# Reworked stage schedule of the two-layer kernel: lead and placement of the softmax maxima, start-up order, late mask turns, and buffer fills moved into the schedule

A Trainium2 kernel in raw Bass, reviewed for correctness before it was run.

## The reference

~~~python
import numpy as np
import jax
import jax.numpy as jnp
def _softmax(x, axis=-1):
    return jax.nn.softmax(x, axis=axis)
def _gelu(x):
    return jax.nn.gelu(x, approximate=True)
def _silu(x):
    return jax.nn.silu(x)
def _sigmoid(x):
    return jax.nn.sigmoid(x)
def _layernorm(x, axis=-1, eps=1e-05):
    m = jnp.mean(x, axis=axis, keepdims=True)
    v = jnp.var(x, axis=axis, keepdims=True)
    return (x - m) / jnp.sqrt(v + eps)
def _scatter_add(tgt, idx, src, axis=0):
    return tgt.at[idx].add(src)
def _segment_sum(src, seg, n):
    return jax.ops.segment_sum(src, seg, n)
kernel_name = 'mk_cond_seq_d2_seqx_r8_4e81e3'
def setup_inputs(seed: int=0):
    np.random.seed(seed)
    _w = jnp.asarray
    def _rec_inputs():
        import jax
        import jax.numpy as jnp
        _rk = jax.random.key(seed)
        x = 1.648e-05 + 1 * jax.random.normal(jax.random.fold_in(_rk, 1), (2, 512, 144), jnp.float32)
        _lenS = 512 - jax.random.randint(jax.random.fold_in(_rk, 7), (2,), 0, max(1, 512 // 4) + 1, jnp.int32)
        _lenS2 = 512 - jax.random.randint(jax.random.fold_in(_rk, 8), (2,), 0, max(1, 512 // 4) + 1, jnp.int32)
        cond_1152 = 0.00914911 + 1.00357 * jax.random.normal(jax.random.fold_in(_rk, 11), (2, 144), jnp.float32)
        return (x, cond_1152)
    x, cond_1152 = _rec_inputs()
    def _L0_cond_setup():
        import jax, jax.numpy as jnp
        import numpy as np
        NUM_HEADS = 16
        NUM_EXPERTS = 4
        TOP_K = 2
        LN_EPS = 1e-06
        def _ln(h):
            mu = jnp.mean(h, axis=-1, keepdims=True)
            var = jnp.var(h, axis=-1, keepdims=True)
            return (h - mu) * jax.lax.rsqrt(var + LN_EPS)
        def _modulate(h, shift, scale):
            return h * (1.0 + scale[:, None, :]) + shift[:, None, :]
        key = jax.random.key(seed)
        ks = jax.random.split(key, 12)
        B, N, C = (8, 128, 144)
        H = 4 * C
        E = NUM_EXPERTS
        s = 0.02
        return {'x': jax.random.normal(ks[0], (B, N, C), jnp.float32), 'c': jax.random.normal(ks[1], (B, C), jnp.float32), 'w_adaln': jax.random.normal(ks[2], (C, 6 * C), jnp.float32) * s, 'b_adaln': jnp.zeros((6 * C,), jnp.float32), 'w_qkv': jax.random.normal(ks[3], (C, 3 * C), jnp.float32) * s, 'b_qkv': jnp.zeros((3 * C,), jnp.float32), 'w_proj': jax.random.normal(ks[4], (C, C), jnp.float32) * s, 'b_proj': jnp.zeros((C,), jnp.float32), 'w_gate': jax.random.normal(ks[5], (C, E), jnp.float32) * s, 'w1': jax.random.normal(ks[6], (E, C, H), jnp.float32) * s, 'b1': jnp.zeros((E, H), jnp.float32), 'w2': jax.random.normal(ks[7], (E, H, C), jnp.float32) * s, 'b2': jnp.zeros((E, C), jnp.float32)}
    _L0_cond_all = _L0_cond_setup()
    _L0_cond_in = {k: v for k, v in _L0_cond_all.items() if k in ('w_adaln', 'b_adaln', 'w_qkv', 'b_qkv', 'w_proj', 'b_proj', 'w_gate', 'w1', 'b1', 'w2', 'b2')}
    del _L0_cond_all
    def _L1_cond_setup():
        import jax, jax.numpy as jnp
        import numpy as np
        B, N, D = (8, 128, 144)
        H = 16
        HD = D // H
        HID = 4 * D
        EPS = 1e-06
        def _ln(x):
            mu = jnp.mean(x, axis=-1, keepdims=True)
            var = jnp.mean(jnp.square(x - mu), axis=-1, keepdims=True)
            return (x - mu) * jax.lax.rsqrt(var + EPS)
        def _modulate(x, shift, scale):
            return x * (1.0 + scale[:, None, :]) + shift[:, None, :]
        def _attn(x, w_qkv, b_qkv, w_proj, b_proj):
            b, n, d = x.shape
            qkv = (x @ w_qkv + b_qkv).reshape(b, n, 3, H, HD)
            q = qkv[:, :, 0].transpose(0, 2, 1, 3)
            k = qkv[:, :, 1].transpose(0, 2, 1, 3)
            v = qkv[:, :, 2].transpose(0, 2, 1, 3)
            scores = jnp.einsum('bhnd,bhmd->bhnm', q, k) * HD ** (-0.5)
            attn = jax.nn.softmax(scores, axis=-1)
            out = jnp.einsum('bhnm,bhmd->bhnd', attn, v)
            out = out.transpose(0, 2, 1, 3).reshape(b, n, d)
            return out @ w_proj + b_proj
        key = jax.random.key(seed)
        ks = jax.random.split(key, 12)
        s = 0.02
        return {'x': jax.random.normal(ks[0], (B, N, D), jnp.float32), 't_emb': jax.random.normal(ks[1], (B, D), jnp.float32), 'w_qkv': jax.random.normal(ks[2], (D, 3 * D), jnp.float32) * s, 'b_qkv': jax.random.normal(ks[3], (3 * D,), jnp.float32) * s, 'w_proj': jax.random.normal(ks[4], (D, D), jnp.float32) * s, 'b_proj': jax.random.normal(ks[5], (D,), jnp.float32) * s, 'w_fc1': jax.random.normal(ks[6], (D, HID), jnp.float32) * s, 'b_fc1': jax.random.normal(ks[7], (HID,), jnp.float32) * s, 'w_fc2': jax.random.normal(ks[8], (HID, D), jnp.float32) * s, 'b_fc2': jax.random.normal(ks[9], (D,), jnp.float32) * s, 'w_ada': jax.random.normal(ks[10], (D, 6 * D), jnp.float32) * s, 'b_ada': jax.random.normal(ks[11], (6 * D,), jnp.float32) * s}
    _L1_cond_all = _L1_cond_setup()
    _L1_cond_in = {k: v for k, v in _L1_cond_all.items() if k in ('w_qkv', 'b_qkv', 'w_proj', 'b_proj', 'w_fc1', 'b_fc1', 'w_fc2', 'b_fc2', 'w_ada', 'b_ada')}
    del _L1_cond_all
    return {'x': x, 'cond_1152': cond_1152, 'L0_cond_w_adaln': _L0_cond_in['w_adaln'], 'L0_cond_b_adaln': _L0_cond_in['b_adaln'], 'L0_cond_w_qkv': _L0_cond_in['w_qkv'], 'L0_cond_b_qkv': _L0_cond_in['b_qkv'], 'L0_cond_w_proj': _L0_cond_in['w_proj'], 'L0_cond_b_proj': _L0_cond_in['b_proj'], 'L0_cond_w_gate': _L0_cond_in['w_gate'], 'L0_cond_w1': _L0_cond_in['w1'], 'L0_cond_b1': _L0_cond_in['b1'], 'L0_cond_w2': _L0_cond_in['w2'], 'L0_cond_b2': _L0_cond_in['b2'], 'L1_cond_w_qkv': _L1_cond_in['w_qkv'], 'L1_cond_b_qkv': _L1_cond_in['b_qkv'], 'L1_cond_w_proj': _L1_cond_in['w_proj'], 'L1_cond_b_proj': _L1_cond_in['b_proj'], 'L1_cond_w_fc1': _L1_cond_in['w_fc1'], 'L1_cond_b_fc1': _L1_cond_in['b_fc1'], 'L1_cond_w_fc2': _L1_cond_in['w_fc2'], 'L1_cond_b_fc2': _L1_cond_in['b_fc2'], 'L1_cond_w_ada': _L1_cond_in['w_ada'], 'L1_cond_b_ada': _L1_cond_in['b_ada']}
def reference(x, cond_1152, L0_cond_w_adaln, L0_cond_b_adaln, L0_cond_w_qkv, L0_cond_b_qkv, L0_cond_w_proj, L0_cond_b_proj, L0_cond_w_gate, L0_cond_w1, L0_cond_b1, L0_cond_w2, L0_cond_b2, L1_cond_w_qkv, L1_cond_b_qkv, L1_cond_w_proj, L1_cond_b_proj, L1_cond_w_fc1, L1_cond_b_fc1, L1_cond_w_fc2, L1_cond_b_fc2, L1_cond_w_ada, L1_cond_b_ada):
    import jax
    import jax.numpy as jnp
    def _L0_cond_ref(x, c, w_adaln, b_adaln, w_qkv, b_qkv, w_proj, b_proj, w_gate, w1, b1, w2, b2):
        import jax, jax.numpy as jnp
        import numpy as np
        NUM_HEADS = 16
        NUM_EXPERTS = 4
        TOP_K = 2
        LN_EPS = 1e-06
        def _ln(h):
            mu = jnp.mean(h, axis=-1, keepdims=True)
            var = jnp.var(h, axis=-1, keepdims=True)
            return (h - mu) * jax.lax.rsqrt(var + LN_EPS)
        def _modulate(h, shift, scale):
            return h * (1.0 + scale[:, None, :]) + shift[:, None, :]
        B, N, C = x.shape
        nh = NUM_HEADS
        hd = C // nh
        mod = jax.nn.silu(c) @ w_adaln + b_adaln
        sh_msa, sc_msa, g_msa, sh_mlp, sc_mlp, g_mlp = jnp.split(mod, 6, axis=-1)
        h = _modulate(_ln(x), sh_msa, sc_msa)
        qkv = (h @ w_qkv + b_qkv).reshape(B, N, 3, nh, hd).transpose(2, 0, 3, 1, 4)
        q, k, v = (qkv[0], qkv[1], qkv[2])
        attn = jax.nn.softmax(jnp.einsum('bhqd,bhkd->bhqk', q, k) * hd ** (-0.5), axis=-1)
        o = jnp.einsum('bhqk,bhkd->bhqd', attn, v).transpose(0, 2, 1, 3).reshape(B, N, C)
        o = o @ w_proj + b_proj
        x = x + g_msa[:, None, :] * o
        xn = _modulate(_ln(x), sh_mlp, sc_mlp)
        xf = xn.reshape(-1, C)
        gate_logits = xf @ w_gate
        topk_logits, topk_idx = jax.lax.top_k(gate_logits, TOP_K)
        gates = jax.nn.softmax(topk_logits, axis=-1)
        cw = jnp.sum(jax.nn.one_hot(topk_idx, NUM_EXPERTS, dtype=xf.dtype) * gates[..., None], axis=1)
        hmid = jax.nn.gelu(jnp.einsum('tc,ech->eth', xf, w1) + b1[:, None, :], approximate=True)
        eo = jnp.einsum('eth,ehc->etc', hmid, w2) + b2[:, None, :]
        moe = jnp.einsum('te,etc->tc', cw, eo).reshape(B, N, C)
        return x + g_mlp[:, None, :] * moe
    def _L1_cond_ref(x, t_emb, w_qkv, b_qkv, w_proj, b_proj, w_fc1, b_fc1, w_fc2, b_fc2, w_ada, b_ada):
        import jax, jax.numpy as jnp
        import numpy as np
        B, N, D = (8, 128, 144)
        H = 16
        HD = D // H
        HID = 4 * D
        EPS = 1e-06
        def _ln(x):
            mu = jnp.mean(x, axis=-1, keepdims=True)
            var = jnp.mean(jnp.square(x - mu), axis=-1, keepdims=True)
            return (x - mu) * jax.lax.rsqrt(var + EPS)
        def _modulate(x, shift, scale):
            return x * (1.0 + scale[:, None, :]) + shift[:, None, :]
        def _attn(x, w_qkv, b_qkv, w_proj, b_proj):
            b, n, d = x.shape
            qkv = (x @ w_qkv + b_qkv).reshape(b, n, 3, H, HD)
            q = qkv[:, :, 0].transpose(0, 2, 1, 3)
            k = qkv[:, :, 1].transpose(0, 2, 1, 3)
            v = qkv[:, :, 2].transpose(0, 2, 1, 3)
            scores = jnp.einsum('bhnd,bhmd->bhnm', q, k) * HD ** (-0.5)
            attn = jax.nn.softmax(scores, axis=-1)
            out = jnp.einsum('bhnm,bhmd->bhnd', attn, v)
            out = out.transpose(0, 2, 1, 3).reshape(b, n, d)
            return out @ w_proj + b_proj
        ada = jax.nn.silu(t_emb) @ w_ada + b_ada
        shift_a, scale_a, gate_a, shift_f, scale_f, gate_f = jnp.split(ada, 6, axis=-1)
        x = x + gate_a[:, None, :] * _attn(_modulate(_ln(x), shift_a, scale_a), w_qkv, b_qkv, w_proj, b_proj)
        h = _modulate(_ln(x), shift_f, scale_f)
        h = jax.nn.gelu(h @ w_fc1 + b_fc1, approximate=True) @ w_fc2 + b_fc2
        return x + gate_f[:, None, :] * h
    x = _L0_cond_ref(x, cond_1152, L0_cond_w_adaln, L0_cond_b_adaln, L0_cond_w_qkv, L0_cond_b_qkv, L0_cond_w_proj, L0_cond_b_proj, L0_cond_w_gate, L0_cond_w1, L0_cond_b1, L0_cond_w2, L0_cond_b2)
    x = _L1_cond_ref(x, cond_1152, L1_cond_w_qkv, L1_cond_b_qkv, L1_cond_w_proj, L1_cond_b_proj, L1_cond_w_fc1, L1_cond_b_fc1, L1_cond_w_fc2, L1_cond_b_fc2, L1_cond_w_ada, L1_cond_b_ada)
    return x
_drawn_inputs = setup_inputs
def setup_inputs(seed=0):
    import zlib
    import numpy as np
    out = dict(_drawn_inputs(seed))
    spreads = {'L0_cond_b_adaln': (0.0, 0.543),
     'L0_cond_b_qkv': (0.0, 0.8),
     'L0_cond_b_proj': (0.0, 0.436),
     'L0_cond_b1': (0.0, 0.8),
     'L0_cond_b2': (0.0, 0.707)}
    factors = {'cond_1152': 2.848,
     'L0_cond_w_adaln': 3.024,
     'L0_cond_w_qkv': 8.0,
     'L0_cond_w_proj': 8.0,
     'L0_cond_w_gate': 5.685,
     'L0_cond_w1': 7.248,
     'L0_cond_w2': 6.61,
     'L1_cond_w_qkv': 8.0,
     'L1_cond_b_qkv': 8.0,
     'L1_cond_w_proj': 8.0,
     'L1_cond_b_proj': 57.674,
     'L1_cond_w_fc1': 6.724,
     'L1_cond_b_fc1': 26.282,
     'L1_cond_w_fc2': 6.51,
     'L1_cond_b_fc2': 63.759,
     'L1_cond_w_ada': 5.663,
     'L1_cond_b_ada': 8.0}
    for name, (base, spread) in spreads.items():
        noise = np.random.default_rng([zlib.crc32(name.encode()), seed]).standard_normal(out[name].shape)
        drawn = base * np.exp(spread * noise) if base else spread * noise
        out[name] = jnp.asarray(drawn.astype(out[name].dtype))
    for name, factor in factors.items():
        out[name] = (out[name] * factor).astype(out[name].dtype)
    return out
~~~

## The kernel before

This version passed the check below.

Parts that the change does not touch are left out, as marked.

~~~python
from contextlib import ExitStack
import concourse.bass as bass
from concourse import mybir
F32 = mybir.dt.float32
BF16 = mybir.dt.bfloat16
I32 = mybir.dt.int32
ALU = mybir.AluOpType
ACT = mybir.ActivationFunctionType
AX = mybir.AxisListType
P = 128
B, N, C = 2, 512, 144
NT = N // P
NH, HD = 16, 9
NP = NH // 2
CR = C - P
E, HID = 4, 4 * C
CH = E * HID // P
E2 = E // 2
CHH = CH // 2
CH1 = -(-HID // P)
L = 2
EPS = 1e-6
SCALE = HD ** -0.5
PARTS = 3
PAIRS = 6
PROWS = PAIRS * HD
MPARTS = 2
SROWS = PROWS + MPARTS
HALF = 64
QRUNS = ((0, 0, 3), (1, 3, 2), (2, 5, 1))
KRUNS = ((0, 3), (3, 2), (5, 1))
G = 4
HG = NH // G
OW = 32
LEAD = 14
STACK = {0: ((0, 2), (16, 1), (32, 0)), 1: ((49, 1), (65, 0)), 2: ((82, 0),)}
BIAS_ROWS = (48, 81, 98)
ROWS = 99
MASK1, MASK2 = 49, 82
WCOLS = {}
_at = 0
for _name, _n in (("qkv0", 3 * C), ("proj0", C), ("gate", E), ("w1", E * HID),
                  ("qkv1", 3 * C), ("proj1", C), ("fc1", HID)):
    WCOLS[_name] = (_at, _n)
    _at += _n
WN = _at
UNITS = NP * NT
GU = 2 * NT
SLOTS = [(g, k) for g in range(HG) for k in range(NT)]
def qk(l, b):
    return [("qk", l, b, c) for c in (2, 0, 1)]
def v(l, b):
    return [("v", l, b, k) for k in range(NT // 2)]
class Order:
    def __init__(self):
        self.s = []
        self.unit = 0
        self.behind = []
        self.pending = None
    def add(self, *stages):
        self.s += stages
    def maxima(self, count):
        for _ in range(count):
            u = self.unit
            self.unit += 1
            self.add(("max", u))
            self.turn_maxima()
            if u % GU == GU - 1:
                m = u // GU
                self.behind = [[("msplit", m, 0)], [("msplit", m, 1), ("mturn", m)]]
    def turn_maxima(self):
        if self.behind:
            self.add(*self.behind.pop(0))
    def slot(self, n, i, units=0):
        g, k = SLOTS[i]
        for half in range(2):
            self.add(("slot", n, g, k, half))
            self.turn_maxima()
            self.maxima(units // 2)
        self.sums()
        self.pending = (n, g, k)
    def sums(self):
        if self.pending is None:
            return
        n, g, k = self.pending
        self.pending = None
        self.add(("sum", n, g, k))
        if k == NT - 1:
            self.add(("ocopy", n, g))
        if k == 0 and g:
            self.add(("oturn", n, g - 1))
    def sums_end(self, n):
        self.sums()
        self.add(("oturn", n, HG - 1))
def fc1(b, half, lo, hi):
    return ("fc1", b, half, lo, hi)
def fc2(b, e, j):
    return ("fc2", b, e, j)
def schedule():
    o = Order()
    o.add(("ada", 0, 0), ("ln", 0, 0, 0), ("ada", 0, 1), ("ada", 0, 2), ("turn", 0, 0, "qkv"))
    o.add(*qk(0, 0), *v(0, 0), ("ln", 0, 1, 0), ("turn", 0, 1, "qkv"), ("ada", 1, 0), ("ada", 1, 1))
    o.add(*qk(0, 1), *v(0, 1), ("ada", 1, 2))
    o.maxima(LEAD)
    for i in range(16):
        o.slot(0, i, 2)
    beside = {1: [("osplit", 0, 0)], 2: [("turn", 0, 0, "proj")], 3: [("proj", 0, 0), ("ln", 0, 0, 1)],
              6: [("turn", 0, 0, "mlp")], 7: [("gate", 0)], 8: [fc1(0, 0, 0, 5)], 9: [fc1(0, 0, 5, CHH)],
              10: [fc2(0, 0, 0)], 11: [fc2(0, 0, 1)], 12: [fc2(0, 1, 0)], 13: [fc1(0, 1, 0, 4)],
              14: [fc2(0, 1, 1)], 15: [fc1(0, 1, 4, CHH)]}
    for i in range(16):
        o.slot(1, i, 2 if o.unit < 2 * UNITS else 0)
        if i == 0:
            o.add(("oturn", 0, HG - 1))
        o.add(*beside.get(i, []))
    o.add(fc2(0, 2, 0))
    o.sums_end(1)
    o.add(fc2(0, 2, 1), ("osplit", 0, 1), ("turn", 0, 1, "proj"), fc2(0, 3, 0), ("proj", 0, 1), ("ln", 0, 1, 1),
          fc2(0, 3, 1), ("addmoe", 0), ("turn", 0, 1, "mlp"), ("ln", 1, 0, 0), ("gate", 1))
    o.add(fc1(1, 0, 0, 5), ("turn", 1, 0, "qkv"), *qk(1, 0), fc1(1, 0, 5, CHH), *v(1, 0))
    o.add(fc2(1, 0, 0), fc2(1, 0, 1), fc2(1, 1, 0))
    for stage in (fc1(1, 1, 0, 4), fc2(1, 1, 1), fc1(1, 1, 4, CHH)):
        o.maxima(4)
        o.add(stage)
    o.maxima(2)
    o.add(fc2(1, 2, 0))
    beside = {0: [fc2(1, 2, 1)], 1: [fc2(1, 3, 0)], 2: [fc2(1, 3, 1), ("addmoe", 1), ("ln", 1, 1, 0)],
              7: [("turn", 1, 1, "qkv")], 9: [("qk", 1, 1, 2)], 10: [("qk", 1, 1, 0)], 11: [("qk", 1, 1, 1)],
              12: [("v", 1, 1, 0)], 13: [("v", 1, 1, 1)]}
    for i in range(16):
        o.slot(2, i, 2 if o.unit < 3 * UNITS else 0)
        o.add(*beside.get(i, []))
    o.sums_end(2)
    o.maxima(2)
    o.add(("osplit", 1, 0))
    o.maxima(2)
    o.add(("turn", 1, 0, "proj"))
    o.maxima(2)
    o.add(("proj", 1, 0), ("ln", 1, 0, 1))
    o.maxima(LEAD - 6)
    beside = {1: [("turn", 1, 0, "mlp")], 3: [("mlp1", 0, 0, 3)], 5: [("mlp1", 0, 3, CH1)], 7: [("mlp2", 0, 0)],
              9: [("mlp2", 0, 1)]}
    for i in range(16):
        o.slot(3, i, 2 if o.unit < 4 * UNITS else 0)
        o.add(*beside.get(i, []))
    o.sums_end(3)
    o.add(("osplit", 1, 1), ("turn", 1, 1, "proj"), ("proj", 1, 1), ("ln", 1, 1, 1), ("turn", 1, 1, "mlp"),
          ("mlp1", 1, 0, CH1), ("mlp2", 1, 0), ("mlp2", 1, 1))
    assert o.unit == 4 * UNITS
    return o.s
SCHED = schedule()
LATE0, LATE1 = 10, 6
PIECES = (((0, 2), (2, NP)), ((0, 4), (4, NP)), ((0, 2), (2, NP)), ((0, 4), (4, NP)))
LOADS = 8
def banks_used(stage):
    kind = stage[0]
    if kind == "ada":
        return 0, B if stage[1:] == (0, 0) else 1
    if kind == "turn":
        return 0, 2
    if kind in ("qk", "v", "mturn"):
        return 0, 1
    if kind in ("fc1", "mlp1"):
        return 0, stage[-1] - stage[-2]
    if kind == "slot":
        return 0, 2
    if kind in ("max", "proj"):
        return 2, 0
    if kind in ("oturn", "gate", "fc2", "mlp2"):
        return 1, 0
    return 0, 0
S_AT, T_AT = [0], [0]
for _stage in SCHED:
    _s, _t = banks_used(_stage)
    S_AT.append(S_AT[-1] + _s)
    T_AT.append(T_AT[-1] + _t)
WHERE = {_stage: _i for _i, _stage in enumerate(SCHED)}
assert len(WHERE) == len(SCHED)
def t_end(*stage):
    return T_AT[WHERE[stage] + 1]
def s_end(*stage):
    return S_AT[WHERE[stage] + 1]
def scores_ended(n):
    return t_end("slot", n, HG - 1, NT - 1, 1)
def hidden_parts(e):
    lo, parts = (e % E2) * HID, []
    while lo < (e % E2 + 1) * HID:
        hi = min((lo // P + 1) * P, (e % E2 + 1) * HID)
        parts.append((lo // P, lo % P, lo % P + hi - lo))
        lo = hi
    return parts
def hidden_made(i, c):
    for j in range(i - 1, -1, -1):
        if SCHED[j][0] in ("fc1", "mlp1") and SCHED[j][-2] <= c < SCHED[j][-1]:
            return T_AT[j] + c - SCHED[j][-2] + 1
def hidden_read(i, c):
    for j in range(i - 1, -1, -1):
        stage = SCHED[j]
        if stage[0] == "mlp2" and c < CH1 or stage[0] == "fc2" and c in [p[0] for p in hidden_parts(stage[2])]:
            return S_AT[j + 1]
def build(nc, t, out):
    ctx = ExitStack()
    with ctx:
        def sb(name, shape, dt=F32):
            return ctx.enter_context(nc.sbuf_tensor(name, shape, dt))
        def sem(name):
            return ctx.enter_context(nc.semaphore(name))
        S_BANKS = [ctx.enter_context(nc.psum_tensor(f"sbank{i}", [P, 512], F32)) for i in range(3)]
        T_BANKS = [ctx.enter_context(nc.psum_tensor(f"tbank{i}", [P, 512], F32)) for i in range(4)]
        O_BANK = ctx.enter_context(nc.psum_tensor("obank", [P, 512], F32))
        NS, NTB = len(S_BANKS), len(T_BANKS)
        qk_dram = nc.dram_tensor("qk_parts", (B * L, 2, PROWS, NH, N), BF16, kind="Internal").ap()
        mod_dram = nc.dram_tensor("modulation", (L, 3, B, 2, C), F32, kind="Internal").ap()
# ... lines 214 to 249 left out
        Qs = [sb(f"Qs{b}", [P, NP, N], BF16) for b in range(B)]
        Ks = [sb(f"Ks{b}", [P, NP, N], BF16) for b in range(B)]
        Va = [sb(f"Va{b}", [P, NT, NH, OW]) for b in range(B)]
        probs = sb("prob", [P, 2, G, N])
        oT = sb("oT", [P, 2, N])
# ... lines 255 to 313 left out
        def _(sp):
# ... lines 315 to 347 left out
            for i, stage in enumerate(SCHED):
                if stage[0] == "qk":
# ... lines 350 to 365 left out
                    if c == 1:
                        sp.wait_ge(qk_out[n], 12 * 16)
                        if n < B:
                            sp.wait_ge(buf_ready, n + 1)
                        else:
                            sp.wait_ge(t_full, scores_ended(n - B))
# ... lines 372 to 378 left out
                if stage[0] == "ada" and stage[1:] != (0, 0):
                    _, l, part = stage
                    sp.wait_ge(t_free, T_AT[i + 1])
                    sp.dma_start(mod_dram[l, part], mod_row[l, part][:, :, :]).then_inc(mod_out, 16)
                if stage[0] == "slot" and stage[4] == 0 and late:
# ... lines 384 to 388 left out
                if stage[0] == "mturn":
                    m = stage[1]
                    b, hp = m // HG % B, 2 * (m % HG)
                    sp.wait_ge(t_free, T_AT[i + 1])
                    for par in range(2):
                        r = HALF * par + PROWS
# ... lines 395 to 397 left out
        def _(pool):
            G_ = nc.gpsimd
# ... lines 400 to 420 left out
            step = [0]
            def link(ins):
                step[0] += 1
                ins.then_inc(pool_step, 1)
# ... lines 425 to 440 left out
            for m, first in ((mask1, MASK1), (mask2, MASK2)):
                G_.affine_select(out=m[:, :], in_=m[:, :], compare_op=ALU.is_ge, fill=0.0, base=-first,
                                 pattern=[[0, 1]], channel_multiplier=1)
            for m in (ident, identb):
                G_.affine_select(out=m[:, :], in_=m[:, :], compare_op=ALU.not_equal, fill=1.0, base=0,
                                 pattern=[[-1, P]], channel_multiplier=1)
            G_.affine_select(out=before[:, :, :], in_=before[:, :, :], compare_op=ALU.is_gt, fill=0.0, base=0,
                             pattern=[[1, E], [-1, E]], channel_multiplier=0).then_inc(c_ready, 1)
            pool.wait_ge(c_ready, 1)
# ... lines 450 to 456 left out
            pool.wait_ge(qk_split, 6)
            for name, last in (("proj0", "gate"), ("w1", "w1"), ("qkv1", "fc1")):
                a = WCOLS[name][0]
                split_weights(a, sum(WCOLS[last]) - a).then_inc(w_split, 1)
        @block.vector
        def _(dve):
            V = nc.vector
            step = [0]
            def signal(ins):
                step[0] += 1
                ins.then_inc(dve_step, 1)
                return step[0]
            def link(ins):
                dve.wait_ge(dve_step, signal(ins))
            def take(at):
                dve.wait_ge(s_full, at + 1)
                return S_BANKS[at % NS]
            turned = {b: [s for s in SCHED if s[0] == "turn" and s[2] == b] for b in range(B)}
            prepared = [0, 0]
            def natural_free(b):
                if prepared[b]:
                    dve.wait_ge(t_full, t_end(*turned[b][prepared[b] - 1]))
                prepared[b] += 1
            def split_stack(b, src):
                col = {part: [r for rows in STACK.values() for r, q in rows if q == part] for part in range(PARTS)}
                at = {part: [stN[b][:, :, r:r + CR] for r in rows] for part, rows in col.items()}
                left = rest[b][:, :, :]
                done = signal(V.tensor_copy(at[0][0], src))
                yield
                dve.wait_ge(dve_step, done)
                V.tensor_copy(at[0][1], at[0][0]).then_inc(main_ready[b], 1)
                V.tensor_copy(at[0][2], at[0][0])
                done = signal(V.tensor_tensor(left, src, at[0][0], ALU.subtract))
                yield
                dve.wait_ge(dve_step, done)
                done = signal(V.tensor_copy(at[1][0], left))
                yield
                dve.wait_ge(dve_step, done)
                done = signal(V.tensor_copy(at[1][1], at[1][0]))
                yield
                dve.wait_ge(dve_step, done)
                V.tensor_tensor(at[2][0], left, at[1][0], ALU.subtract).then_inc(nat_ready[b], 1)
            def heads_innermost(l):
                a = WCOLS[f"qkv{l}"][0]
                for src, dst in ((wqkv[l][:, :], wqk[l][:, :]), (wstk[:, a:a + 3 * C], wqk_stk[l][:, :])):
                    for w in range(2):
                        heads = src[:, w * C:(w + 1) * C].rearrange("p (i a d) -> p d a i", a=2, d=HD)
                        for par in range(2):
                            to = dst[:, w * P:(w + 1) * P].rearrange("p (d a i) -> p d a i", a=2, i=NP)
                            V.tensor_copy(to[:, :, par], heads[:, 0:HD - 1, par])
                        lo = 2 * P + w * NH
                        ins = V.tensor_copy(dst[:, lo:lo + NH].rearrange("p (a i) -> p a i", a=2),
                                            heads[:, HD - 1])
                ins.then_inc(w_ready, 1)
            def norm(l, b, second):
                shift, scale = 3 * second, 3 * second + 1
                for k in range(NT):
                    ins = V.bn_stats(stats[:, b, k, :], x[:, b, k, :])
                done = signal(ins)
                yield
                dve.wait_ge(dve_step, done)
                for k in range(NT):
                    ins = V.bn_aggr(mv[:, b, k, :], stats[:, b, k, :])
                done = signal(ins)
                yield
                dve.wait_ge(dve_step, done)
                natural_free(b)
                def centre(tiles):
                    for k in tiles:
                        ins = V.scalar_tensor_tensor(hN[b][:, k, :], x[:, b, k, :], mv[:, b, k, 0:1],
                                                     mod[l][:, b, scale, :], ALU.subtract, ALU.mult)
                    return ins
                amid = l or second
                done = signal(V.tensor_scalar(var[:, b, :], mv[:, b, :, 1], EPS, None, ALU.add))
                yield
                dve.wait_ge(dve_step, done)
                r, bits = rs[:, b, :], rs[:, b, :].bitcast(I32)
                done = signal(V.tensor_single_scalar(bits, var[:, b, :].bitcast(I32), 1, ALU.arith_shift_right))
                yield
                dve.wait_ge(dve_step, done)
                done = signal(V.tensor_scalar(bits, bits, -1.0, float(0x5F3759DF), ALU.mult, ALU.add))
                yield
                dve.wait_ge(dve_step, done)
                for newton in range(3):
                    if amid:
                        centre([newton])
                    done = signal(V.tensor_tensor(nw[:, b, 0, :], r, r, ALU.mult))
                    yield
                    dve.wait_ge(dve_step, done)
                    if amid and newton == 1:
                        centre([3])
                    done = signal(V.scalar_tensor_tensor(nw[:, b, 1, :], nw[:, b, 0, :], -0.5, var[:, b, :],
                                                         ALU.mult, ALU.mult))
                    yield
                    dve.wait_ge(dve_step, done)
                    done = signal(V.scalar_tensor_tensor(r, nw[:, b, 1, :], 1.5, r, ALU.add, ALU.mult))
                    yield
                    dve.wait_ge(dve_step, done)
                if not amid:
                    dve.wait_ge(t_free, t_end("ada", 0, 0))
                    done = signal(centre(range(NT)))
                    yield
                    dve.wait_ge(dve_step, done)
                for k in range(NT):
                    ins = V.scalar_tensor_tensor(hN[b][:, k, :], hN[b][:, k, :], rs[:, b, k:k + 1],
                                                 mod[l][:, b, shift, :], ALU.mult, ALU.add)
                done = signal(ins)
                yield
                dve.wait_ge(dve_step, done)
                yield from split_stack(b, hN[b][:, :, P:C])
            beside = []
            def advance():
                while beside:
                    if next(beside[0], "ended") != "ended":
                        return
                    beside.pop(0)
            def finish():
                while beside:
                    advance()
            def gate_rows(l, b, gate):
                return mod[l][:, b, gate, :].unsqueeze(1).to_broadcast([P, NT, C])
            def split_chunk(c, copied):
                rows = (P, P, 2 * NH)[c]
                f, q = qkf[0:rows, c, :], qkp[0:rows, c, :, :]
                dve.wait_ge(t_free, copied)
                done = signal(V.tensor_tensor(f, f, q[:, 0, :], ALU.subtract))
                yield
                dve.wait_ge(dve_step, done)
                done = signal(V.tensor_copy(q[:, 1, :], f))
                yield
                dve.wait_ge(dve_step, done)
                V.tensor_tensor(q[:, 2, :], f, q[:, 1, :], ALU.subtract).then_inc(qk_split, 1)
            def bias_of_experts(b):
                dve.wait_ge(cw_ready, b + 1)
                dve.wait_ge(ld_w[0], 16 * LATE0)
                for e in range(E):
                    for k in range(NT):
                        if e == 0:
                            ins = V.tensor_scalar(y[b][:, k, :], b2bc[:, 0, :], cw[b][:, k, 0:1], None, ALU.mult)
                        else:
                            ins = V.scalar_tensor_tensor(y[b][:, k, :], b2bc[:, e, :], cw[b][:, k, e:e + 1],
                                                         y[b][:, k, :], ALU.mult, ALU.add)
                    done = signal(ins)
                    yield
                    dve.wait_ge(dve_step, done)
            def add_gated(l, b):
                done = signal(V.tensor_tensor(y[b][:, :, :], y[b][:, :, :], gate_rows(l, b, 5), ALU.mult))
                yield
                dve.wait_ge(dve_step, done)
                ins = V.tensor_tensor(x[:, b], x[:, b], y[b][:, :, :], ALU.add)
                if l:
                    ins.then_inc(x_ready, 1)
                    return
                done = signal(ins)
                yield
                dve.wait_ge(dve_step, done)
            for b in range(B):
                for r in BIAS_ROWS:
                    V.memset(stN[b][:, :, r:r + 1], 1.0)
            V.memset(ones[:, :], 1.0)
            V.memset(siluBr[:, :, :], 1.0)
            pair_of_ones = 0x3F803F80
            for b in range(B):
                V.memset(Ks[b][:, :, :].bitcast(I32), pair_of_ones).then_inc(buf_ready, 1)
                link(V.memset(Va[b][:, :, :, :], 0.0))
                V.memset(Va[b][:, :, :, HD:HD + 1], 1.0).then_inc(v_ready[b], 1)
            first_turn = [True]
            for i, stage in enumerate(SCHED):
                kind, s_at = stage[0], S_AT[i]
                if kind == "ada" and stage[1:] == (0, 0):
                    dve.wait_ge(silu_exp, 2)
                    V.tensor_scalar(ex[:, :], ex[:, :], 1.0, None, ALU.add)
                    link(V.tensor_scalar(exr[:, :], exr[:, :], 1.0, None, ALU.add))
                    V.reciprocal(ex[:, :], ex[:, :])
                    link(V.reciprocal(exr[:, :], exr[:, :]))
                    V.tensor_tensor(cT[:, :], cT[:, :], ex[:, :], ALU.mult)
                    link(V.tensor_tensor(cTr[:, :], cTr[:, :], exr[:, :], ALU.mult))
                    for b in range(B):
                        V.tensor_scalar(siluB[:, b, :], ones[:, :], cT[:, b:b + 1], None, ALU.mult)
                        ins = V.tensor_scalar(siluBr[0:CR, b, :], ones[0:CR, :], cTr[:, b:b + 1], None, ALU.mult)
                    ins.then_inc(silu_done, 1)
                elif kind == "ln":
                    _, l, b, second = stage
                    if l == 0 and not second:
                        dve.wait_ge(ld_x[b], 16)
                    for part in range(3):
                        if l or second and part:
                            dve.wait_ge(mod_in[l][part], 16)
                    beside.append(norm(l, b, second))
                elif kind == "turn":
                    finish()
                    if first_turn[0]:
                        first_turn[0] = False
                        dve.wait_ge(ld_qkv, 16)
                        dve.wait_ge(w_split, 1)
                        heads_innermost(0)
                elif kind == "qk":
                    _, l, b, c = stage
                    beside.append(split_chunk(c, T_AT[i + 1]))
                    if l == 0 and b == 0 and c == 1:
                        finish()
                elif kind == "osplit":
                    _, l, b = stage
                    finish()
                    natural_free(b)
                    beside.append(split_stack(b, oN[b][:, :, P:C]))
                    finish()
                elif kind == "proj":
                    _, l, b = stage
                    finish()
                    dve.wait_ge(mod_in[l][1], 16)
                    for i2 in range(2):
                        bank, tiles = take(s_at + i2), slice(2 * i2, 2 * i2 + 2)
                        V.tensor_tensor(attn[:, tiles, :], bank[:, 0:2 * C].rearrange("p (t c) -> p t c", t=2),
                                        gate_rows(l, b, 2)[:, tiles, :], ALU.mult).then_inc(s_free, 1)
                    dve.wait_ge(s_free, s_at + 2)
                    link(V.tensor_tensor(x[:, b], x[:, b], attn[:, :, :], ALU.add))
                elif kind == "gate":
                    b = stage[1]
                    bank = take(s_at)
                    V.tensor_copy(lg[:, :, :], bank[:, 0:NT * E].rearrange("p (t e) -> p t e", e=E))\
                        .then_inc(s_free, 1)
                    dve.wait_ge(s_free, s_at + 1)
                    me = lg[:, :, :].unsqueeze(3).to_broadcast([P, NT, E, E])
                    other = lg[:, :, :].unsqueeze(2).to_broadcast([P, NT, E, E])
                    V.tensor_tensor(cmp[:, 0], other, me, ALU.is_gt)
                    V.tensor_tensor(cmp[:, 1], other, me, ALU.is_equal)
                    link(V.tensor_reduce(gmax[:, :], lg[:, :, :], AX.X, ALU.max))
                    V.tensor_tensor(lg[:, :, :], lg[:, :, :], gmax[:, :].unsqueeze(2).to_broadcast([P, NT, E]),
                                    ALU.subtract).then_inc(logit_ready, 1)
                    early = before[:, :, :].unsqueeze(1).to_broadcast([P, NT, E, E])
                    link(V.tensor_tensor(cmp[:, 1], cmp[:, 1], early, ALU.mult))
                    link(V.tensor_tensor(cmp[:, 0], cmp[:, 0], cmp[:, 1], ALU.add))
                    link(V.tensor_reduce(rank[:, :, :], cmp[:, 0], AX.X, ALU.add))
                    dve.wait_ge(gate_exp, b + 1)
                    link(V.scalar_tensor_tensor(gex[:, :, :], rank[:, :, :], 2.0, gex[:, :, :], ALU.is_lt, ALU.mult))
                    link(V.tensor_reduce(gsum[:, :], gex[:, :, :], AX.X, ALU.add))
                    link(V.reciprocal(gsum[:, :], gsum[:, :]))
                    V.tensor_tensor(cw[b][:, :, :], gex[:, :, :], gsum[:, :].unsqueeze(2).to_broadcast([P, NT, E]),
                                    ALU.mult).then_inc(cw_ready, 1)
                    beside.append(bias_of_experts(b))
                elif kind == "fc1":
                    _, b, half, lo, hi = stage
                    if (b, half, lo) == (0, 1, 0):
                        dve.wait_ge(ld_w[1], 16 * LATE1)
                        dve.wait_ge(w_split, 4)
                        heads_innermost(1)
                elif kind == "fc2":
                    _, b, e, j = stage
                    if (e, j) == (0, 0):
                        finish()
                    elif j == 0:
                        dve.wait_ge(s_free, s_at)
# ... lines 710 to 715 left out
                    for _ in range(6):
                        advance()
                elif kind == "addmoe":
                    b = stage[1]
                    dve.wait_ge(s_free, s_at)
                    beside.append(add_gated(0, b))
                    finish()
                elif kind == "mlp2":
                    _, b, j = stage
# ... lines 725 to 728 left out
                    dve.wait_ge(s_free, s_at + 1)
                    link(V.tensor_tensor(y[b][:, tiles, :], y[b][:, tiles, :], gate_rows(1, b, 5)[:, tiles, :], ALU.mult))
                    V.tensor_tensor(x[:, b, tiles, :], x[:, b, tiles, :], y[b][:, tiles, :], ALU.add)\
                        .then_inc(x_ready, 1)
# ... lines 733 to 744 left out
                elif kind == "sum":
                    for _ in range(2):
                        advance()
                elif kind == "msplit":
                    _, m, second = stage
                    if second:
# ... lines 751 to 753 left out
                    else:
                        if m >= 2:
                            dve.wait_ge(t_full, t_end("mturn", m - 2))
                        dve.wait_ge(s_free, s_end("max", GU * m + GU - 1))
                        V.tensor_copy(mpart[:, m % 2, :, 0, :], nmax[:, m % 2, :, :]).then_inc(m_first, 1)
# ... lines 759 to 770 left out
        def _(act):
            A = nc.scalar
# ... lines 773 to 779 left out
            for i, stage in enumerate(SCHED):
                kind, t_at = stage[0], T_AT[i]
                if kind == "ada":
# ... lines 783 to 787 left out
                    for j in range(B if stage[1:] == (0, 0) else 1):
                        bank = take(t_at + j)
                        for r in range(2):
# ... lines 791 to 794 left out
                            else:
                                ins = A.activation(mod_row[l, part][:, r, :], bank[0:B, cols], ACT.Copy, bias=bias)
                        ins.then_inc(t_free, 1)
                elif kind == "turn":
                    _, l, b, what = stage
                    buf = "b" if what == "mlp" else "a"
                    if l and what == "qkv":
                        act.wait_ge(s_full, s_end("proj", 0, b))
                    bank = take(t_at)
                    A.activation(hT[buf, b][:, :], bank[:, :], ACT.Copy).then_inc(t_free, 1)
                    bank = take(t_at + 1)
                    A.activation(hS[buf, b][:, :], bank[0:ROWS, 0:N // 2].bitcast(BF16), ACT.Copy).then_inc(t_free, 1)
                elif kind == "qk":
                    _, l, b, c = stage
# ... lines 809 to 813 left out
                    A.activation(qkf[0:rows, c, :], bank[0:rows, :], ACT.Copy)
                    A.activation(qkp[0:rows, c, 0, :], bank[0:rows, :], ACT.Copy).then_inc(t_free, 1)
                elif kind == "v":
                    _, l, b, k = stage
                    n = B * l + b
                    if n < B:
                        act.wait_ge(v_ready[n], 1)
                    else:
                        act.wait_ge(p_used, NT * HG * (n - 1))
                    bank = take(t_at)
                    A.activation(Va[b][:, 2 * k:2 * k + 2, :, 0:HD],
                                 bank[:, 0:2 * C].rearrange("p (t h d) -> p t h d", t=2, d=HD),
                                 ACT.Copy).then_inc(t_free, 1)
                elif kind == "gate":
                    b = stage[1]
# ... lines 829 to 832 left out
                elif kind in ("fc1", "mlp1"):
# ... lines 834 to 836 left out
                    for c in range(lo, hi):
# ... lines 838 to 840 left out
                        bank = take(t_at + c - lo)
                        A.activation(hmid[0:rows, c, :], bank[0:rows, :], ACT.Gelu_apprx_tanh).then_inc(t_free, 1)
                elif kind == "slot":
                    _, n, g, k, half = stage
# ... lines 845 to 847 left out
                    for j in range(2):
                        bank = take(t_at + j)
                        A.activation(probs[:, k % 2, 2 * half + j, :], bank[:, :], ACT.Exp, scale=SCALE)\
                            .then_inc(t_free, 1)
                elif kind == "mturn":
                    m = stage[1]
# ... lines 854 to 856 left out
                    A.activation(mT[:, m % 2, :], bank[0:2 * MPARTS * GU, 0:P // 2].bitcast(BF16), ACT.Copy)\
                        .then_inc(t_free, 1)
                elif kind == "ocopy":
                    _, n, g = stage
                    gn = HG * n + g
                    act.wait_ge(p_used, NT * (gn + 1))
                    if gn >= 2:
                        act.wait_ge(s_full, s_end("oturn", (gn - 2) // HG, (gn - 2) % HG))
                    A.activation(oT[:, gn % 2, :], O_BANK[:, :], ACT.Copy).then_inc(o_copied, 1)
            stores = [(s[1], s[2]) for s in SCHED if s[0] == "mlp2"]
# ... lines 867 to 873 left out
        def _(pe):
            M = nc.tensor
# ... lines 876 to 880 left out
            def fill_t(at):
                if at >= NTB:
                    pe.wait_ge(t_free, at - NTB + 1)
                return T_BANKS[at % NTB]
            def stacked(name, lo, hi):
                a, _ = WCOLS[name]
                return wstk[:, a + lo:a + hi]
            for i, stage in enumerate(SCHED):
# ... lines 889 to 918 left out
                elif kind == "qk":
                    _, l, b, c = stage
                    h, s = hT["a", b], hS["a", b]
                    if c == 2:
                        pe.wait_ge(t_free, t_end("turn", l, b, "qkv"))
                        pe.wait_ge(w_ready, 1 + l)
                    lo, cols = c * P, (P, P, 2 * NH)[c]
# ... lines 926 to 929 left out
                elif kind == "v":
                    _, l, b, k2 = stage
                    h, s = hT["a", b], hS["a", b]
                    pe.wait_ge(*((ld_qkv, 16) if l == 0 else (ld_w[1], 16 * LATE1)))
                    bank = fill_t(t_at)
                    for k in range(2):
# ... lines 936 to 941 left out
                elif kind == "proj":
                    _, l, b = stage
                    h, s = hT["a", b], hS["a", b]
                    pe.wait_ge(t_free, t_end("turn", l, b, "proj"))
                    pe.wait_ge(w_split, 2 if l == 0 else 4)
                    pe.wait_ge(ld_w[l], 16 * (LATE1 if l else LATE0))
                    for i2 in range(2):
                        bank = fill_s(s_at + i2)
# ... lines 950 to 955 left out
                elif kind == "gate":
                    b = stage[1]
                    h, s = hT["b", b], hS["b", b]
                    pe.wait_ge(t_free, t_end("turn", 0, b, "mlp"))
                    bank = fill_s(s_at)
                    for k in range(NT):
# ... lines 962 to 965 left out
                elif kind in ("fc1", "mlp1"):
# ... lines 967 to 969 left out
                    first, last = stage[-2:]
                    pe.wait_ge(w_split, 3 if kind == "fc1" else 4)
                    pe.wait_ge(t_free, t_end("turn", 0 if kind == "fc1" else 1, b, "mlp"))
                    for c in range(first, last):
                        rows = P if kind == "fc1" else min(P, HID - c * P)
# ... lines 975 to 979 left out
                elif kind in ("fc2", "mlp2"):
# ... lines 981 to 986 left out
                    for k in range(2):
                        at = slice((2 * j + k) * P, (2 * j + k + 1) * P)
                        for c, lo, hi in parts:
                            if k == 0:
                                pe.wait_ge(t_free, hidden_made(i, c))
                            if kind == "fc2":
                                chunk = CHH * (stage[2] // E2) + c
# ... lines 994 to 1028 left out
                elif kind == "sum":
                    _, n, g, k = stage
                    b, gn = n % B, HG * n + g
                    if k == 0 and gn:
                        pe.wait_ge(o_copied, gn)
                    pe.wait_ge(t_free, t_end("slot", n, g, k, 1))
                    for j in range(G):
                        ins = M.matmul(O_BANK[OW * j:OW * (j + 1), :], Va[b][:, k, G * g + j, :],
# ... lines 1037 to 1047 left out
def kernel(**inputs):
# ... lines 1049 to 1054 left out
    for name, value in inputs.items():
        a = _np.ascontiguousarray(value)
        arrays[f"in_{name}_dram"] = a
        args[name] = nc.dram_tensor(f"in_{name}_dram", a.shape, _mybir.dt.from_np(a.dtype),
                                    kind="ExternalInput").ap()
    out = nc.dram_tensor("out_0_dram", (B, N, C), F32, kind="ExternalOutput").ap()
# ... lines 1061 to 1064 left out
~~~

## The change

The change reorders the static stage list that SP, DVE, ACT and PE walk, so that the Tensor, Vector and Scalar engines wait less on each other. The row maxima run 16 units ahead of the score slots instead of 14, and each group's transpose is held back a few turns so that the split on the Vector engine is ready when the Tensor engine gets there. At start-up the first batch goes straight to its qkv projection: the `Ks`/`Va` fills become `fill` stages and two of the modulation products move later. In the second attention, maxima are taken out of the first eight slots, where the Vector engine is busy with projection, layernorm and gating.

~~~diff
--- before.py
+++ after.py
@@ -31,9 +31,9 @@
 KRUNS = ((0, 3), (3, 2), (5, 1))
 G = 4
 HG = NH // G
 OW = 32
-LEAD = 14
+LEAD = 16
 STACK = {0: ((0, 2), (16, 1), (32, 0)), 1: ((49, 1), (65, 0)), 2: ((82, 0),)}
 BIAS_ROWS = (48, 81, 98)
 ROWS = 99
 MASK1, MASK2 = 49, 82
@@ -66,9 +66,9 @@
             self.add(("max", u))
             self.turn_maxima()
             if u % GU == GU - 1:
                 m = u // GU
-                self.behind = [[("msplit", m, 0)], [("msplit", m, 1), ("mturn", m)]]
+                self.behind = [[("msplit", m, 0)], [("msplit", m, 1)], [], [], [("mturn", m)]]
     def turn_maxima(self):
         if self.behind:
             self.add(*self.behind.pop(0))
     def slot(self, n, i, units=0):
@@ -97,48 +97,54 @@
 def fc2(b, e, j):
     return ("fc2", b, e, j)
 def schedule():
     o = Order()
-    o.add(("ada", 0, 0), ("ln", 0, 0, 0), ("ada", 0, 1), ("ada", 0, 2), ("turn", 0, 0, "qkv"))
-    o.add(*qk(0, 0), *v(0, 0), ("ln", 0, 1, 0), ("turn", 0, 1, "qkv"), ("ada", 1, 0), ("ada", 1, 1))
-    o.add(*qk(0, 1), *v(0, 1), ("ada", 1, 2))
+    o.add(("ada", 0, 0), ("ln", 0, 0, 0), ("turn", 0, 0, "qkv"), ("fill", 0), *qk(0, 0), *v(0, 0))
+    o.add(("ada", 0, 1), ("ada", 0, 2), ("fill", 1), ("ln", 0, 1, 0), ("ada", 1, 0), ("ada", 1, 1))
+    o.add(("turn", 0, 1, "qkv"), *qk(0, 1), *v(0, 1), ("ada", 1, 2), ("finish", 0))
     o.maxima(LEAD)
     for i in range(16):
         o.slot(0, i, 2)
-    beside = {1: [("osplit", 0, 0)], 2: [("turn", 0, 0, "proj")], 3: [("proj", 0, 0), ("ln", 0, 0, 1)],
-              6: [("turn", 0, 0, "mlp")], 7: [("gate", 0)], 8: [fc1(0, 0, 0, 5)], 9: [fc1(0, 0, 5, CHH)],
-              10: [fc2(0, 0, 0)], 11: [fc2(0, 0, 1)], 12: [fc2(0, 1, 0)], 13: [fc1(0, 1, 0, 4)],
-              14: [fc2(0, 1, 1)], 15: [fc1(0, 1, 4, CHH)]}
+    beside = {1: [("oturn", 0, HG - 1), ("osplit", 0, 0)], 2: [("turn", 0, 0, "proj")],
+              3: [("proj", 0, 0), ("ln", 0, 0, 1)], 6: [("turn", 0, 0, "mlp")], 7: [("gate", 0)]}
+    for i in range(8):
+        o.slot(1, i)
+        o.add(*beside.get(i, []))
+    beside = {8: [fc1(0, 0, 5, CHH)], 9: [fc2(0, 0, 0)], 10: [fc2(0, 0, 1)], 11: [fc2(0, 1, 0)],
+              13: [fc1(0, 1, 0, 4)]}
+    o.maxima(2)
+    o.add(fc1(0, 0, 0, 5))
+    for i in range(8, 16):
+        o.slot(1, i, min(2, 2 * UNITS - o.unit))
+        o.add(*beside.get(i, []))
+    assert o.unit == 2 * UNITS
+    o.add(fc2(0, 1, 1))
+    o.sums()
+    o.add(fc1(0, 1, 4, CHH), ("oturn", 1, HG - 1), ("osplit", 0, 1), fc2(0, 2, 0), ("turn", 0, 1, "proj"),
+          fc2(0, 2, 1), ("proj", 0, 1), ("ln", 0, 1, 1), fc2(0, 3, 0), fc2(0, 3, 1), ("addmoe", 0), ("ln", 1, 0, 0))
+    o.add(("turn", 0, 1, "mlp"), ("gate", 1), fc1(1, 0, 0, 5), ("turn", 1, 0, "qkv"), fc1(1, 0, 5, CHH))
+    o.add(*qk(1, 0), *v(1, 0), fc2(1, 0, 0), fc2(1, 0, 1), fc2(1, 1, 0), fc1(1, 1, 0, 4), fc2(1, 1, 1))
+    o.maxima(4)
+    o.add(fc1(1, 1, 4, CHH))
+    o.maxima(6)
+    o.add(fc2(1, 2, 0))
+    o.maxima(4)
+    o.add(fc2(1, 2, 1))
+    o.maxima(2)
+    beside = {0: [fc2(1, 3, 0)], 1: [fc2(1, 3, 1), ("addmoe", 1), ("ln", 1, 1, 0)], 6: [("turn", 1, 1, "qkv")],
+              7: [("qk", 1, 1, 2)], 8: [("qk", 1, 1, 0)], 9: [("qk", 1, 1, 1)], 10: [("v", 1, 1, 0)],
+              11: [("v", 1, 1, 1)]}
     for i in range(16):
-        o.slot(1, i, 2 if o.unit < 2 * UNITS else 0)
-        if i == 0:
-            o.add(("oturn", 0, HG - 1))
+        o.slot(2, i, 4 if i > 14 else 2 if o.unit < 3 * UNITS else 0)
         o.add(*beside.get(i, []))
-    o.add(fc2(0, 2, 0))
-    o.sums_end(1)
-    o.add(fc2(0, 2, 1), ("osplit", 0, 1), ("turn", 0, 1, "proj"), fc2(0, 3, 0), ("proj", 0, 1), ("ln", 0, 1, 1),
-          fc2(0, 3, 1), ("addmoe", 0), ("turn", 0, 1, "mlp"), ("ln", 1, 0, 0), ("gate", 1))
-    o.add(fc1(1, 0, 0, 5), ("turn", 1, 0, "qkv"), *qk(1, 0), fc1(1, 0, 5, CHH), *v(1, 0))
-    o.add(fc2(1, 0, 0), fc2(1, 0, 1), fc2(1, 1, 0))
-    for stage in (fc1(1, 1, 0, 4), fc2(1, 1, 1), fc1(1, 1, 4, CHH)):
-        o.maxima(4)
-        o.add(stage)
+    o.sums()
     o.maxima(2)
-    o.add(fc2(1, 2, 0))
-    beside = {0: [fc2(1, 2, 1)], 1: [fc2(1, 3, 0)], 2: [fc2(1, 3, 1), ("addmoe", 1), ("ln", 1, 1, 0)],
-              7: [("turn", 1, 1, "qkv")], 9: [("qk", 1, 1, 2)], 10: [("qk", 1, 1, 0)], 11: [("qk", 1, 1, 1)],
-              12: [("v", 1, 1, 0)], 13: [("v", 1, 1, 1)]}
-    for i in range(16):
-        o.slot(2, i, 2 if o.unit < 3 * UNITS else 0)
-        o.add(*beside.get(i, []))
-    o.sums_end(2)
-    o.maxima(2)
-    o.add(("osplit", 1, 0))
+    o.add(("oturn", 2, HG - 1), ("osplit", 1, 0))
     o.maxima(2)
     o.add(("turn", 1, 0, "proj"))
-    o.maxima(2)
+    o.maxima(4)
     o.add(("proj", 1, 0), ("ln", 1, 0, 1))
-    o.maxima(LEAD - 6)
+    o.maxima(LEAD - 12)
     beside = {1: [("turn", 1, 0, "mlp")], 3: [("mlp1", 0, 0, 3)], 5: [("mlp1", 0, 3, CH1)], 7: [("mlp2", 0, 0)],
               9: [("mlp2", 0, 1)]}
     for i in range(16):
         o.slot(3, i, 2 if o.unit < 4 * UNITS else 0)
@@ -552,9 +558,9 @@
                     done = signal(V.scalar_tensor_tensor(r, nw[:, b, 1, :], 1.5, r, ALU.add, ALU.mult))
                     yield
                     dve.wait_ge(dve_step, done)
                 if not amid:
-                    dve.wait_ge(t_free, t_end("ada", 0, 0))
+                    dve.wait_ge(t_free, T_AT[WHERE["ada", 0, 0]] + b + 1)
                     done = signal(centre(range(NT)))
                     yield
                     dve.wait_ge(dve_step, done)
                 for k in range(NT):
@@ -615,12 +621,8 @@
                     V.memset(stN[b][:, :, r:r + 1], 1.0)
             V.memset(ones[:, :], 1.0)
             V.memset(siluBr[:, :, :], 1.0)
             pair_of_ones = 0x3F803F80
-            for b in range(B):
-                V.memset(Ks[b][:, :, :].bitcast(I32), pair_of_ones).then_inc(buf_ready, 1)
-                link(V.memset(Va[b][:, :, :, :], 0.0))
-                V.memset(Va[b][:, :, :, HD:HD + 1], 1.0).then_inc(v_ready[b], 1)
             first_turn = [True]
             for i, stage in enumerate(SCHED):
                 kind, s_at = stage[0], S_AT[i]
                 if kind == "ada" and stage[1:] == (0, 0):
@@ -634,8 +636,16 @@
                     for b in range(B):
                         V.tensor_scalar(siluB[:, b, :], ones[:, :], cT[:, b:b + 1], None, ALU.mult)
                         ins = V.tensor_scalar(siluBr[0:CR, b, :], ones[0:CR, :], cTr[:, b:b + 1], None, ALU.mult)
                     ins.then_inc(silu_done, 1)
+                elif kind == "fill":
+                    b = stage[1]
+                    cleared = signal(V.memset(Va[b][:, :, :, :], 0.0))
+                    V.memset(Ks[b][:, :, :].bitcast(I32), pair_of_ones).then_inc(buf_ready, 1)
+                    dve.wait_ge(dve_step, cleared)
+                    V.memset(Va[b][:, :, :, HD:HD + 1], 1.0).then_inc(v_ready[b], 1)
+                elif kind == "finish":
+                    finish()
                 elif kind == "ln":
                     _, l, b, second = stage
                     if l == 0 and not second:
                         dve.wait_ge(ld_x[b], 16)
~~~

## The check

The check is the build for the chip, then a run in the instruction-level simulator with its race detector on. The run must end, and the outputs must be finite and agree with the reference within bounds. The ways it can end:

A. it passes
B. a data race: two accesses to the same memory (SBUF, PSUM or DRAM) that nothing orders, a PSUM bank conflict among them
C. a semaphore race: a wait that different increments can meet, or an increment or clear that is not ordered with a wait and can change what the wait sees
D. deadlock or hang: instructions wait on each other for ever, whether the build finds the cycle, the simulator stops, or the run times out
E. NaN or inf turns up in an output or on the way
F. wrong values: finite, but they differ from the reference by more than the check allows
G. a read of memory that was never written or still holds another tile's data, or an access out of bounds
H. the build refuses the kernel: no space, an operand or instruction that the hardware rules do not allow, or a check of the builder such as low-precision accumulation
I. the chip stops the program with an error

## The review, before the run

SP, DVE, ACT and PE walk the same `SCHED` in order, so the main question is whether each stage's producer still stands ahead of it.

**Maxima against score slots (highest risk).** `UNITS = NP * NT` is 32 and `GU` is 8. Group `m` therefore covers units 8m..8m+7, and `b, hp = m // HG % B, 2 * (m % HG)` gives m = 4n+g. The `mturn` stage makes SP write the split maxima into rows from `PROWS` up of `Qs`, for two head pairs. Slot (n, g, k) scores those same four heads over all 512 queries (`Va[b][:, k, G * g + j, :]`). So `mturn` 4n+g must precede slot (n, g, 0, 0) in the list.

- n=0: units 0..15 lead. Unit 7 puts `mturn` 0 after unit 12. Group 1 ends at unit 15, and `mturn` 1 falls at slot 1, needed at slot 4. Groups 2 and 3 turn at slots 5 and 9, needed at 8 and 12. Good. The counter is at 48 after slot 15.
- n=1: group 4 ends at unit 39 in slot (0, 11) and turns in slot 13. Group 5 ends at unit 47 and turns in n=1 slot 2, needed at slot 4. Good.
- n=1, group 6 is units 48..55. The new loop `for i in range(8): o.slot(1, i)` issues no units. `o.maxima(2)` adds 48 and 49. `o.slot(1, i, min(2, 2 * UNITS - o.unit))` then adds 50,51 in slot 8, 52,53 in slot 9 and 54,55 in slot 10. With the longer `behind` list, `mturn` 6 lands in the first half of slot 12. Slot (1, 2, 0, 0) is slot 8, so it stands well ahead of its own maxima. Group 7 has the same fault: units 56..63 end in slot 14, but it is needed at slot 12.
- The old list had 46 units at this point and two more per slot. Unit 55 fell in slot 4 and `mturn` 6 in slot 5.
- n=2 starts with 4+6+4+2 = 16 units ahead and two per slot. n=3 has 4+2+2+4+4 = 16. Both are in order.

`assert o.unit == 2 * UNITS` holds (48+2+14 = 64). It checks the total, not the order.

The PE wait inside the slot is not shown, but the mask rows arrive by DMA, so PE must wait for that DMA's semaphore. The cycle is then as follows. PE at slot (1, 2, 0, 0) waits for SP's DMA of `mturn` 6. SP waits `sp.wait_ge(t_free, T_AT[i + 1])` for ACT's copy. ACT stands at the same slot waiting for PE's scores. DVE waits in `max` for banks that PE never fills.

**Other places checked.**
- Fills: `buf_ready` still reaches 1 then 2, one per `fill`. `v_ready[b]` rises after the zero memset is ordered by `dve.wait_ge(dve_step, cleared)`. Both precede the `v` stages and the SP waits.
- `T_AT[WHERE["ada", 0, 0]] + b + 1`: ACT increments once per batch bank, so b=0 needs one and b=1 needs two. Safe.
- `mpart` and `mT` are double-buffered by `m % 2`. `mturn` m still precedes `msplit` m+2, because eight units pop all five `behind` entries.
- `hidden_made`: `fc1` pieces 0..5 and 5..9 precede `fc2` for experts 0 and 1. `fc1(0, 1, 0, 4)` overwrites only chunks 0..3 while `fc2(0, 1, 1)` reads 4..8. Safe.
- `oturn(0, 3)` moved to slot (1, 1) still follows `ocopy(0, 3)` and precedes `osplit(0, 0)`.
- `finish` before the first maxima only drains the q/k splits whose copies are already scheduled.
- Stage names stay unique, the bank counts are rederived from `SCHED`, and numerics and shapes are untouched.

The place deserving least trust is the n=1 block, slots 8 to 15.

Chances: A 4%, B 2%, C 1%, D 89%, E 1%, F 1%, G 1%, H 1%, I 0%.

Forecast: D.

## The result

The version deadlocked.

~~~text
DeadlockException: Deadlock detected!
simulate(): machine quiescent with 21 timeline(s) still parked — deadlock:
  core 0 I-178: parked on SemWait { wait: SyncWait { sync_type: semaphore, id: 117, ant_name: Some("t_free"), wait_mode: sem_ge_imm, wait_value: Some(155), wait_reg: None }, receive_overhead_ns: 0 }
  core 0 I-2241: parked on SemWait { wait: SyncWait { sync_type: semaphore, id: 116, ant_name: Some("t_full"), wait_mode: sem_ge_imm, wait_value: Some(133), wait_reg: None }, receive_overhead_ns: 8 }
  core 0 I-2243: parked on DeviceAcquire { device: Engine { engine: Activation, component: WAIT_STAGE }, role: OTHER, parts: DeviceParts { mask: 65535, mode: 0 } }
  core 0 I-2245: parked on DeviceAcquire { device: Engine { engine: Activation, component: WAIT_STAGE }, role: OTHER, parts: DeviceParts { mask: 65535, mode: 0 } }
  core 0 I-2247: parked on DeviceAcquire { device: Engine { engine: Activation, component: WAIT_STAGE }, role: OTHER, parts: DeviceParts { mask: 65535, mode: 0 } }
  core 0 I-2249: parked on DeviceAcquire { device: Engine { engine: Activation, component: WAIT_STAGE }, role: OTHER, parts: DeviceParts { mask: 65535, mode: 0 } }
  core 0 I-3593: parked on SemWait { wait: SyncWait { sync_type: semaphore, id: 155, ant_name: Some("m_in6"), wait_mode: sem_ge_imm, wait_value: Some(32), wait_reg: None }, receive_overhead_ns: 12 }
  core 0 I-5217: parked on SemWait { wait: SyncWait { sync_type: semaphore, id: 96, ant_name: Some("barrier_Pool_Activation_PE_DVE_SP_gather"), wait_mode: sem_ge_imm, wait_value: Some(4), wait_reg: None }, receive_overhead_ns: 8 }
  core 0 I-949: parked on SemWait { wait: SyncWait { sync_type: semaphore, id: 114, ant_name: Some("s_full"), wait_mode: sem_ge_imm, wait_value: Some(109), wait_reg: None }, receive_overhead_ns: 7 }
  core 0 I-951: parked on DeviceAcquire { device: Engine { engine: DVE, component: WAIT_STAGE }, role: OTHER, parts: DeviceParts { mask: 65535, mode: 0 } }
  core 0 I-953: parked on DeviceAcquire { device: Engine { engine: DVE, component: WAIT_STAGE }, role: OTHER, parts: DeviceParts { mask: 65535, mode: 0 } }
  core 0 I-954: parked on DeviceAcquire { device: Engine { engine: DVE, component: WAIT_STAGE }, role: OTHER, parts: DeviceParts { mask: 65535, mode: 0 } }
  core 0 I-955: parked on DeviceAcquire { device: Engine { engine: DVE, component: WAIT_STAGE }, role: OTHER, parts: DeviceParts { mask: 65535, mode: 0 } }
  core 0 I-956: parked on DeviceAcquire { device: Engine { engine: DVE, component: WAIT_STAGE }, role: OTHER, parts: DeviceParts { mask: 65535, mode: 0 } }
[cut]
~~~

## The repair

A later version passed the same check. Against the failing version:

~~~diff
--- before.py
+++ after.py
@@ -67,18 +67,20 @@
             self.turn_maxima()
             if u % GU == GU - 1:
                 m = u // GU
                 self.behind = [[("msplit", m, 0)], [("msplit", m, 1)], [], [], [("mturn", m)]]
     def turn_maxima(self):
         if self.behind:
             self.add(*self.behind.pop(0))
     def slot(self, n, i, units=0):
         g, k = SLOTS[i]
+        while k == 0 and ("mturn", HG * n + g) not in self.s:
+            self.turn_maxima()
         for half in range(2):
             self.add(("slot", n, g, k, half))
             self.turn_maxima()
             self.maxima(units // 2)
         self.sums()
         self.pending = (n, g, k)
     def sums(self):
         if self.pending is None:
             return
@@ -101,19 +103,19 @@
     o.add(("ada", 0, 0), ("ln", 0, 0, 0), ("turn", 0, 0, "qkv"), ("fill", 0), *qk(0, 0), *v(0, 0))
     o.add(("ada", 0, 1), ("ada", 0, 2), ("fill", 1), ("ln", 0, 1, 0), ("ada", 1, 0), ("ada", 1, 1))
     o.add(("turn", 0, 1, "qkv"), *qk(0, 1), *v(0, 1), ("ada", 1, 2), ("finish", 0))
     o.maxima(LEAD)
     for i in range(16):
         o.slot(0, i, 2)
     beside = {1: [("oturn", 0, HG - 1), ("osplit", 0, 0)], 2: [("turn", 0, 0, "proj")],
               3: [("proj", 0, 0), ("ln", 0, 0, 1)], 6: [("turn", 0, 0, "mlp")], 7: [("gate", 0)]}
     for i in range(8):
-        o.slot(1, i)
+        o.slot(1, i, 2 if 3 <= i < 7 else 0)
         o.add(*beside.get(i, []))
     beside = {8: [fc1(0, 0, 5, CHH)], 9: [fc2(0, 0, 0)], 10: [fc2(0, 0, 1)], 11: [fc2(0, 1, 0)],
               13: [fc1(0, 1, 0, 4)]}
     o.maxima(2)
     o.add(fc1(0, 0, 0, 5))
     for i in range(8, 16):
         o.slot(1, i, min(2, 2 * UNITS - o.unit))
         o.add(*beside.get(i, []))
     assert o.unit == 2 * UNITS
~~~

## Which parts matter

Each of these was run through the same check:

- only the part of the repair at lines 110 to 110 (from `o.slot(1, i)`) of the failing version: deadlocked, as before

## Why

SP, DVE, ACT and PE walk the same list `SCHED`. In this change two stages, `mturn` 6 and `mturn` 7, stand in the list behind the slots that need their results.

**Which stage feeds which slot.** `GU` is 8, so group 6 is units 48..55. By `b, hp = m // HG % B, 2 * (m % HG)`, group 6 belongs to n=1, g=2. Its `mturn` must therefore precede `("slot", 1, 2, 0, 0)`, which is slot i=8 of the second attention.

**Where it lands.**
- After n=0 the counter stands at 16 + 32 = 48.
- The loop `for i in range(8):` with `o.slot(1, i)` issues no units, and `o.maxima(2)` issues 48 and 49.
- Slots 8, 9 and 10 issue 50..55, so unit 55 falls in the second half of slot 10.
- `self.behind` now has five entries. Slot 11 pops four of them, and the first half of slot 12 pops `("mturn", 6)`.

**The message matches these counts.**
- *PE.* The wait `m_in6` ≥ 32 fits two DMAs of 16 each (`for par in range(2):`). The waiting line is left out.
- *ACT.* T banks before slot 8 are 21 at start-up, 1 + 64 + 4 through n=0, 32 + 1 for slots 0..7 and `mturn` 5, 4 for two turns, and 5 for `fc1`. They add up to 132. Its first bank needs `t_full` ≥ 133, the printed value.
- *SP.* Slot 8 (4), `fc1(0, 0, 5, CHH)` (4), slots 9..11 (12), half of slot 12 (2) and `mturn` 6 (1) bring 132 to 155. `sp.wait_ge(t_free, T_AT[i + 1])` asks for 155, the printed value.
- *DVE.* S banks before slot 8 are 50 units × 2, five `oturn`, two for `proj` and one for `gate`, which is 108. Unit 50 follows the first half of slot 8 and needs `s_full` ≥ 109, the printed value.

**The cycle.** PE is at `("slot", 1, 2, 0, 0)` and waits for SP's DMA at `mturn` 6, later in the list. SP has reached that stage and waits for ACT's copy there. ACT is still at slot (1, 2, 0, 0) and waits for scores that PE has not issued. DVE is just past the slot, waiting for unit 50 from PE.

Group 7 has the same fault. Unit 63 falls in slot 14, and `mturn` 7 lands only after unit 66, though slot 12 needs it. The run stopped before that point.

**The repair.** Both hunks are needed.
- `o.slot(1, i, 2 if 3 <= i < 7 else 0)` moves units 48..55 into slots 3..6. Run alone, it still deadlocked. Slot 7 pops the two `msplit` entries and `o.maxima(2)` pops the two empty ones. `slot` then adds `("slot", 1, 2, 0, 0)` before `turn_maxima()` pops `mturn` 6, so the stage is one pop late. Group 7 would also be late: unit 63 falls in slot 10 and `mturn` 7 in slot 13.
- `while k == 0 and ("mturn", HG * n + g) not in self.s:` drains the pending entries before the slot is added, so both `mturn` 6 and `mturn` 7 come first. Alone (not run), it would spin for ever while the list is built: at slot 8 only units 48 and 49 of group 6 exist, so nothing is pending and `turn_maxima()` adds nothing.

Together they cure the order itself. The repair has no unrelated lines. It leaves the `fill` stages, the `b + 1` wait and the moved `oturn` as they were in the failing version.

**Not settled.** The message is cut and gives no engine name for the `m_in6` and `t_free` waits. The first is assigned to PE because `t_full` has not reached 133, the second to SP by the count.

## On a chip

It would hang on a chip too (not run): the waits are real semaphore waits in separate in-order engine streams, and the code's list order closes the cycle on any machine. The Trainium skill's page "Debugging Trainium Hangs" names an unsatisfiable set of semaphore waits as a cause of kernel hangs.

## The review in hindsight

The review named the cause and chose the right letter. The deciding step was to derive the required order first ("So `mturn` 4n+g must precede slot (n, g, 0, 0) in the list") and then count units group by group through the first two attentions, with a shorter count for the last two. It placed `mturn` 6 in "the first half of slot 12" against a need at slot 8, and the printed `t_free` value of 155 agrees with that place. It also saw that the `o.unit == 2 * UNITS` assertion "checks the total, not the order".

The PE wait was left out of the listing, and the review inferred it from the DMA. The message shows a parked wait on `m_in6`, which fits. The parked waits that the tool printed agree with its cycle of PE, SP, ACT and DVE.

One phrase is loose: slot 8 is not ahead of all its maxima, since units 48 and 49 precede it and 50..55 follow. That did not affect the forecast. It also found group 7 without counting where `mturn` 7 lands, which is after unit 66.

## What to carry to other kernels

When a static stage list is reordered, write down for each consumer stage which producer stage must stand before it, and count both positions with real numbers for every group. Totals that come out right say nothing about order. Where a producer is emitted through a delay queue, count the pops as well: here moving the units earlier was still one pop too late, and the run of that part alone deadlocked. Where the queue is drained just before the consumer is added, check that the producer's work has already been issued; otherwise the drain has nothing to add.
